# A change to a kernel

A Trainium2 kernel in raw Bass. Each change is traced through the code before it is run; then its result is given, and at the end why.

## The inputs

From the reference program:

~~~python
kernel_name = 'mk_recurrent_d2_jaxref_r8_5e4010'
~~~

The reference program's inputs, by name, type and shape:

~~~text
L0_attn_inputs: float32 [8, 1024, 128]
L0_attn_ln1_scale: float32 [128]
L0_attn_ln1_bias: float32 [128]
L0_attn_Wq: float32 [128, 16, 8]
L0_attn_bq: float32 [16, 8]
L0_attn_Wk: float32 [128, 16, 8]
L0_attn_bk: float32 [16, 8]
L0_attn_Wv: float32 [128, 16, 8]
L0_attn_bv: float32 [16, 8]
L0_attn_Wo: float32 [16, 8, 128]
L0_attn_bo: float32 [128]
L0_attn_ln2_scale: float32 [128]
L0_attn_ln2_bias: float32 [128]
L0_attn_W1: float32 [128, 512]
L0_attn_b1: float32 [512]
L0_attn_W2: float32 [512, 128]
L0_attn_b2: float32 [128]
L0_ffn_ln_gamma: float32 [128]
L0_ffn_ln_beta: float32 [128]
L0_ffn_abel_w: float32 [128, 128]
L0_ffn_abel_b: float32 [128]
L0_ffn_moe_gate_w: float32 [128, 8]
L0_ffn_moe_gate_b: float32 [8]
L0_ffn_ew1: float32 [8, 128, 256]
L0_ffn_eb1: float32 [8, 256]
L0_ffn_ew2: float32 [8, 256, 128]
L0_ffn_eb2: float32 [8, 128]
L0_ffn_gens: float32 [3, 128, 128]
L0_ffn_gc_w: float32 [256, 1]
L0_ffn_gc_b: float32 [1]
L1_attn_nu_log: float32 [32]
L1_attn_theta_log: float32 [32]
L1_attn_B_re: float32 [32, 128]
L1_attn_B_im: float32 [32, 128]
L1_attn_C_re: float32 [128, 32]
L1_attn_C_im: float32 [128, 32]
L1_attn_D_mat: float32 [128, 128]
L1_attn_W1: float32 [128, 512]
L1_attn_W2: float32 [512, 128]
L1_attn_res_logit: float32 []
L1_ffn_gate_w: float32 [128, 8]
L1_ffn_gate_b: float32 [8]
L1_ffn_rw1: float32 [8, 128, 256]
L1_ffn_rb1: float32 [8, 256]
L1_ffn_rw2: float32 [8, 128, 256]
L1_ffn_rb2: float32 [8, 256]
L1_ffn_rw3: float32 [8, 256, 128]
L1_ffn_rb3: float32 [8, 128]
L1_ffn_sw1: float32 [2, 128, 256]
L1_ffn_sb1: float32 [2, 256]
L1_ffn_sw2: float32 [2, 128, 256]
L1_ffn_sb2: float32 [2, 256]
L1_ffn_sw3: float32 [2, 256, 128]
L1_ffn_sb3: float32 [2, 128]
~~~

## The kernel

This version passes the check below. Parts that the changes do not touch are left out, as marked.

~~~python
from contextlib import ExitStack
import numpy as np
import concourse.bass as bass
from concourse import mybir
F32 = mybir.dt.float32
F32R = mybir.dt.float32r
I32 = mybir.dt.int32
ALU = mybir.AluOpType
ACT = mybir.ActivationFunctionType
AX = mybir.AxisListType
P = 128
B, S, D = 8, 1024, 128
T = S // P
NT = B * T
C = 512
NC = S // C
TC = C // P
E = 8
NS = 2
HC = 2
MC = 4
KEPS = 0.001
MAGIC = 12582912.0
HALF_PI_TURNS = 0.25
SETS = [[0, 1, 2, 3], [4, 5, 6, 7]]
NSETS = len(SETS)
NQ = 2 * NSETS
SET_OF = {b: h for h, bs in enumerate(SETS) for b in bs}
REGION = [len(bs) * S + C for bs in SETS]
ROWS_X = [E * r + (E - 1) * C for r in REGION]
NTILE = [2 * len(bs) * S // C + E - 1 for bs in SETS]
MAXT = max(NTILE)
PAIRS = [2 * len(bs) * S for bs in SETS]
ROWS_Y = [n + (2 * E - 1) * 2 * C for n in PAIRS]
TILES = [(q, t) for q in range(NQ) for t in range(NTILE[q % NSETS])]
BASE = [TILES.index((q, 0)) for q in range(NQ)]
XW = 130
YW = 129
GROUPS = [[0], [1], [2], [3], [4, 5], [6, 7]]
GROUP_OF = {b: g for g, bs in enumerate(GROUPS) for b in bs}
ZR = 3
XR = 3
ER = 3
RR = 4
HD, HE = 4, 4
NW_CHUNKS = 9
NEG, NGM = 7, 18
def tile_stage(kind, u):
    layer = TILES[u][0] // NSETS
    return {"X": f"X{layer}", "Eu": f"E{layer}u", "Ed": f"E{layer}d"}[kind], TILES[u]
EXPM_TERMS = 9
EXPM_SQUARINGS = 4
EXPM_STEPS = EXPM_TERMS + EXPM_SQUARINGS + 2
BANKS = {"FA": (1,), "FK": (1,), "FC": (1,), "FR": (1,), "EB": (1,), "ZT": (1,), "AG": (1, 1, 1), "RP": (1,), "RQ": (1,), "K": (1,), "V": (1,),
         "Q": (1,), "KS": (2,), "G": (1,), "QT": (1,), "O": (1,), "YT": (2,), "U0": (1,), "D0": (1,),
         "X0": (2,), "E0u": (1, 1), "E0d": (1, 1), "T3": (2,), "LG": (1,), "BU": (1,), "FO": (1,), "Y": (2,),
         "U1": (1,), "D1": (1,), "SU": (1, 1), "SD": (1,), "X1": (2,), "E1u": (1, 1, 1, 1), "E1d": (1,),
         "W2": (1, 1), "W3": (1, 1, 1, 1, 1)}
def banks_of(s, i):
    if s == "XP":
        return (1, 1) if EXPM_TERMS <= i[0] < EXPM_TERMS + EXPM_SQUARINGS else (1,)
    if s == "W":
        return (1,) if i[0] in (0, 1, 2) else ()
    return BANKS.get(s, ())
WORK = {"FA": "PE .8 DVE .5", "FK": "PE 2.5 DVE 1", "FC": "PE .8 DVE .4", "FR": "PE 1.2 DVE 1.2", "EB": "PE .5 DVE .2",
        "XF": "SP .1", "LN": "DVE 6.5 ACT 7.7", "ZT": "PE .5 ACT .6", "AG": "PE 1.9 DVE 2.2 ACT 1.1 SP .1", "AD": "DVE 2.5",
        "RA": "DVE 3", "RP": "PE .3 DVE 3.2 POOL 16", "TB": "DVE 3.5 SP 4", "WM": "DVE .2 ACT .3", "WN": "DVE .4",
        "K": "PE .9 DVE 2.1", "V": "PE .9 ACT 1.5", "Q": "PE .9 DVE 2.1", "KS": "PE 3.5 DVE .3 ACT .3", "DN": "DVE 5",
        "G": "PE .5 ACT .3", "QT": "PE .5 ACT .6", "O": "PE .9 DVE .7", "L2": "DVE 5.5 ACT 3.9 POOL 2.4", "XB": "SP 3",
        "YT": "PE .5 ACT .6 DVE .7", "U0": "PE .7 ACT .7", "D0": "PE 3.6 DVE .7",
        "LX": "SP 3", "LU": "SP 4", "LR": "SP 3", "X0": "PE .5 ACT .6 DVE 1", "E0u": "PE 1.4 ACT 1.4", "E0d": "PE 1.8 DVE .9 POOL 4",
        "X1": "PE .5 ACT .6 DVE 1", "E1u": "PE 2.8 ACT 1.4 DVE 1.5", "E1d": "PE 1.8 DVE .7 POOL 4",
        "W": "SP 4 ACT 1.1 DVE 1.2 SP 5", "XP": "PE .9 DVE .9", "W2": "SP 4 PE 1 ACT 1.2", "W3": "PE 1.8 ACT 1.6 DVE .9 SP 4",
        "EG": "DVE 2.6", "S5": "SP 4 DVE 11", "SN": "ACT 2", "GM": "DVE 2.6", "WL": "SP 12 DVE 1.5",
        "YL": "SP 7", "CA": "DVE .7 ACT .3", "CZ": "ACT 3.9", "CW": "DVE .5 ACT 3.1", "CS": "DVE 6.8 ACT 1.1", "CX": "DVE 2.5",
        "L3": "DVE 5.5 ACT 3.9", "T3": "PE .5 ACT 1.3 DVE .7", "LG": "PE 1.6 DVE .8 ACT .3", "LS": "DVE 4",
        "RQ": "PE .3 DVE 3.2 POOL 16", "BU": "PE .7 DVE .9", "FO": "PE .9 DVE 2.1", "Y": "PE 1.6 ACT .6 DVE .7",
        "SU": "PE 1.4 ACT .7 DVE .75", "SD": "PE 3.6 DVE .7 SP 3", "U1": "PE .7 ACT .6", "D1": "PE 3.6 DVE .7",
        "YF": "SP 9", "FS": "ACT 3.1 DVE 4", "FU": "ACT 1.1 DVE 2.5 SP 2"}
WORK = {s: list(zip(w.split()[::2], map(float, w.split()[1::2]))) for s, w in WORK.items()}
TABLE = {"AG": "gelu", "E0u": "gelu", "U0": "tanh", "U1": "tanh", "SU": "silu", "E1u": "silu", "CS": "silu", "FU": "silu",
         "LG": "exp", "SN": "silu"}
def chains():
    every = range(B)
    start = [("FA", (0,)), ("W", (0,)), ("FK", (0,)), ("FC", (0,)), ("FR", (0,)), ("EB", (0,)), ("XF", (0,))]
    norm = [s for g, bs in enumerate(GROUPS) for s in [("LN", (g,))] + [("ZT", (b, c)) for b in bs for c in range(NC)]]
    route = [s for g, bs in enumerate(GROUPS) for s in [("AG", (b,)) for b in bs] + [("RA", (g,)), ("RP", (g,))]]
    prep = [("W", (k,)) for k in range(1, 3)] + [("XP", (n,)) for n in range(EXPM_STEPS)]
    prep += [(s, (h,)) for h in range(2) for s in ("W2", "W3")]
    later = [("W", (k,)) for k in range(3, NW_CHUNKS)]
    att, mlp, comb, rank1, lru, mlp1, fin = [], [], [], [], [], [], []
    for b in every:
        att += [(s, (b, c)) for c in range(NC) for s in ("K", "V", "Q")] + [("XB", (b,)), ("KS", (b,)), ("DN", (b,)), ("G", (b,))]
        att += [(s, (b, c)) for s in ("QT", "O") for c in range(NC)] + [("L2", (b,))]
        mlp += [("YT", (b, c)) for c in range(NC)]
        mlp += [s for c in range(NC) for s in [("U0", (b, c, k)) for k in range(4)] + [("D0", (b, c))]]
        comb += [(s, (b,)) for s in ("CA", "CZ", "CW", "CS", "CX", "L3")] + [("T3", (b, c)) for c in range(NC)]
        rank1 += [("LG", (b,)), ("LS", (b,)), ("RQ", (b,))]
        lru += [("BU", (b, 0)), ("FO", (b, 0)), ("BU", (b, 1)), ("Y", (b, 0)), ("FO", (b, 1)), ("Y", (b, 1))]
        for c in range(NC):
            mlp1 += [("SU", (b, c, q)) for q in range(4)] + [("SD", (b, c))] + [("U1", (b, c, k)) for k in range(4)] + [("D1", (b, c))]
        fin += [("FS", (b,))] + ([("FU", (b - 1,))] if b else [])
    gammas = [("EG", (k,)) for k in range(NEG)] + [("S5", (0,)), ("SN", (0,))] + [("GM", (k,)) for k in range(NGM)]
    loads = [s for u, i in enumerate(TILES) for s in [("LX", i), ("LU", i), ("LR", i)]]
    return [(9, start), (6, norm), (7, route), (3, prep), (2, later), (1.5, att), (1, mlp), (0, gammas),
            (1, [("AD", (b,)) for b in every]), (0, [("XF", (q,)) for q in range(1, NQ)]),
            (8, [("TB", (q,)) for q in range(NQ)]), (0, [(s, (h,)) for h in range(NSETS) for s in ("WM", "WN")]),
            (5, [("LX", i) for i in TILES]), (5, [("LU", i) for i in TILES]), (5, [("LR", i) for i in TILES]),
            (2, [tile_stage("X", u) for u in range(len(TILES))]), (2, [tile_stage("Eu", u) for u in range(len(TILES))]),
            (2, [tile_stage("Ed", u) for u in range(len(TILES))]), (9, [("WL", (0,))]), (9, [("YL", (b,)) for b in every]),
            (5, comb), (6, rank1), (2, lru), (1, mlp1), (9, [("YF", (b,)) for b in every]), (4, fin + [("FU", (B - 1,))])]
def needs(s, i):
    b, c = i[0], i[-1]
    h = SET_OF.get(b, 0)
    u = TILES.index(i) if s in ("LX", "LU", "LR", "X0", "X1", "E0u", "E0d", "E1u", "E1d") else 0
    out = []
    if s == "FK" or s == "FC" or s == "FR":
        out = [("FA", (0,))]
    elif s == "LN":
        out = [("FR", (0,))] + [("RP", (GROUP_OF[k - ZR],)) for k in GROUPS[b] if k >= ZR]
    elif s == "ZT":
        out = [("LN", (GROUP_OF[b],))]
    elif s == "AG":
        out = [("ZT", (b, 1)), ("FR", (0,))] + ([("AD", (b - 2,))] if b >= 2 else [])
    elif s == "AD":
        out = [("AG", (b,))]
    elif s == "W" and b:
        out = [("W", (b - 1,))]
    elif s == "W2":
        out = [("XP", (EXPM_STEPS - 1,)), ("EB", (0,))]
    elif s == "TB":
        out = [("RP", (GROUP_OF[SETS[b][-1]],))] if b < NSETS else [("RQ", (SETS[b - NSETS][-1],))]
    elif s == "WM":
        out = [("RA", (GROUP_OF[SETS[b][-1]],))]
    elif s == "K":
        out = [("AG", (b,)), ("FC", (0,))]
    elif s == "L2" and b:
        out = [("YT", (b - 1, 1))]
    elif s == "YT":
        out = [("L2", (b,)), ("W", (0,))] + ([("U0", (b - 1, c, 3))] if b else [])
    elif s == "S5":
        out = [("RP", (len(GROUPS) - 1,))]
    elif s == "LX":
        out = [("TB", (b,)), ("XF", (b,)), ("W", (NW_CHUNKS - 1,)), ("W3", (1,))] + ([tile_stage("X", u - XR)] if u >= XR else [])
    elif s == "LU":
        out = [("LX", i)] + ([tile_stage("Eu", u - ER)] if u >= ER else [])
    elif s == "LR":
        out = [("LX", i)] + ([tile_stage("Ed", u - RR)] if u >= RR else [])
    elif s in ("X0", "X1"):
        out = [("LX", i)] + ([tile_stage("Eu", u - 2)] if u >= 2 else [])
    elif s in ("E0u", "E1u"):
        out = [("LU", i), ("LR", i), tile_stage("X", u)] + ([tile_stage("Ed", u - 2)] if u >= 2 else [])
    elif s in ("E0d", "E1d"):
        out = [tile_stage("Eu", u)] + ([tile_stage("Ed", u - 2)] if u >= 2 else [])
    elif s == "WL":
        out = [("D0", (B - 1, 1)), ("AD", (B - 1,)), ("SN", (0,))]
    elif s == "YL":
        out = [("WL", (0,)), ("E0d", (h, NTILE[h] - 1)), ("WN", (h,))] + ([("CS", (b - 1,))] if b else [])
    elif s == "CA":
        out = [("YL", (b,))]
    elif s == "L3":
        out = [("SN", (0,))] + ([("D1", (b - ZR, 1))] if b >= ZR else [])
    elif s == "T3" and b:
        out = [("LG", (b - 1,)), ("SU", (b - 1, c, 3)), ("Y", (b - 1, c))]
    elif s == "LG":
        out = [("T3", (b, 1)), ("RP", (len(GROUPS) - 1,))]
    elif s == "BU":
        out = [("T3", (b, c)), ("GM", (NGM - 1,))]
    elif s == "Y" and (b or c):
        out = [("U1", (b, 0, 3) if c else (b - 1, 1, 3))]
    elif s == "SU":
        out = [("T3", (b, i[1]))]
    elif s == "U1":
        out = [("Y", (b, i[1]))]
    elif s == "YF":
        out = [("D1", (B - 1, 1)), ("E1d", (NSETS + h, NTILE[h] - 1))] + ([("FS", (b - 2,))] if b >= 2 else [])
    elif s == "FS":
        out = [("YF", (b,))]
    return out
def schedule():
    left = [(w, list(c)) for w, c in chains()]
    free = {e: 0.0 for e in ("PE", "DVE", "ACT", "POOL", "SP")}
    care = {"PE": 1.0, "DVE": 1.0, "ACT": 0.6, "POOL": 0.1, "SP": 0.05}
    ends, banks, order, table = {}, [0.0] * 8, [], [None]
    def run(s, i, last):
        at = max([0.0] + [ends[n] for n in needs(s, i)] + ([last] if s in ("XP", "W") else []))
        if s == "LN":
            at = max(at, 20.0 + 3.0 * GROUPS[i[0]][-1])
        nb = len(banks_of(s, i))
        busy, lost, done = {}, 0.0, at
        for e, us in WORK[s]:
            if s in ("LN", "RP") and len(GROUPS[i[0]]) > 1:
                us *= 2 if s == "LN" or e == "POOL" else 1
            if e == "PE" and nb:
                done = max([done] + sorted(banks)[:nb][-1:])
            here = busy.get(e, free[e])
            go = max(done, here)
            lost += care[e] * max(0.0, go - here)
            if e == "ACT" and TABLE.get(s, table[0]) != table[0]:
                us += 1.3
                lost += care[e] * 1.3
            if e == "SP":
                busy[e], done = go + 0.1, go + 0.1 + us
            else:
                done = go + us
                busy[e] = done
                done += 0.15
        return lost, busy, done
    last = [0.0] * len(left)
    while any(c for _, c in left):
        best = None
        for n, (w, c) in enumerate(left):
            if c and all(k in ends for k in needs(*c[0])):
                lost, busy, done = run(*c[0], last[n])
                if best is None or lost - w < best[0]:
# ... lines 216 to 223 left out
        for _ in banks_of(s, i):
            banks.pop(0)
            banks.append(max(busy.get("DVE", 0.0), busy.get("ACT", 0.0)))
        order.append((s, i))
    return order
ORDER = schedule()
PLACE = {s: n for n, s in enumerate(ORDER)}
assert len(PLACE) == len(ORDER)
N = {}
TURN = {}
BANK = {}
FILLS, DRAINS = [0] * 8, [0] * 8
HIDDEN, HIDDEN_E = [], []
_seen, _turn = {}, 0
for _s, _i in ORDER:
    _seen[_s] = _seen.get(_s, 0) + 1
    N[_s, _i] = _seen[_s]
    if _s in ("RA", "RP", "LG", "RQ"):
        TURN[_s, _i] = _seen.get("RA" if _s in ("RA", "LG") else "RP", 0) + _seen.get("LG" if _s in ("RA", "LG") else "RQ", 0)
    for _j, _d in enumerate(banks_of(_s, _i)):
        _b = _turn % 8
# ... lines 245 to 247 left out
        DRAINS[_b] += _d
    _down = {"U0": "D0", "U1": "D1", "SU": "SD", "E0u": "E0d", "E1u": "E1d"}.get(_s)
    if _down:
        for _k in range(2 if _s[0] == "E" else 1):
            (HIDDEN_E if _s[0] == "E" else HIDDEN).append(((_s, _i, _k), (_down, _i[:2])))
SLOT, LAST_USE = {}, {}
# ... lines 254 to 259 left out
SPLIT_EXPERTS = {"E0": (), "E1": ()}
DOWN = {(kind, e): HC * (e + (E if kind == "E1" else 0)) for kind, n in (("E0", E), ("E1", E + NS)) for e in range(n)}
# ... lines 262 to 272 left out
NVEC = _n
ROWS_IN = {"bk": 0, "bv": 128, "gb0": 256, "gb1": 264, "bo": 272}
NROW_IN = 400
# ... lines 276 to 279 left out
CONST = {}
# ... lines 281 to 286 left out
NCONST = _n
W0UP, W0REST = 512, 2 * YW + YW + 2
W1UP, W1REST = 1024, 256 + 128 + 4
WREST = W0REST
# ... lines 291 to 294 left out
    def put(name, v):
        o, w = CONST[name]
        c[:, o:o + w] = v
# ... lines 298 to 319 left out
EXP_C = [1.9875691500E-4, 1.3981999507E-3, 8.3334519073E-3, 4.1665795894E-2, 1.6666665459E-1, 5.0000001201E-1]
def parts_of_inverse_two_pi(n):
    two_pi = 2 * 314159265358979323846264338327950288419716939937510582097494
    x = (10 ** 59 << 200) // two_pi
    out = []
    for _ in range(n):
        drop = x.bit_length() - 12
        part = (x >> drop) << drop
        out.append(float(part) * 2.0 ** -200)
        x -= part
    return out
def fused_kernel(nc, x, wpack, wdown, mats, vecs, rows, gates, ebias, gens, consts, fill_in, steps, out):
    with ExitStack() as ctx:
        def sb(name, shape, dt=F32, scope=ctx):
            return scope.enter_context(nc.sbuf_tensor(name, shape, dt))
        def sem(name):
            return ctx.enter_context(nc.semaphore(name))
        def scratch(name, shape):
            return nc.dram_tensor(name, shape, F32, kind="Internal").ap()
# ... lines 339 to 348 left out
        table = sb("table", [P, S])
        zp = sb("zp", [P, ZR, T, XW])
        xg = sb("xg", [P, XR, 4, XW])
        xhi, xlo = sb("xhi", [P, 2, C], F32R), sb("xlo", [P, 2, C], F32R)
# ... lines 353 to 394 left out
        rden = sb("rden", [P, P], scope=first)
        qT = sb("qT", [P, NC, C], scope=first)
        y2 = sb("y2", [P, T, P], scope=first)
        rin = y2[:].rearrange("p t n -> p (t n)")[:, 0:NROW_IN]
        yhi, ylo = sb("yhi", [P, NC, C], F32R, scope=first), sb("ylo", [P, NC, C], F32R, scope=first)
        first.close()
        wr = sb("wr", [P, 3584], F32R)
# ... lines 402 to 404 left out
        dense = ctx.enter_context(ExitStack())
        n3 = sb("n3", [P, NC, C], scope=dense)
        thi, tlo = sb("thi", [P, NC, C], F32R, scope=dense), sb("tlo", [P, NC, C], F32R, scope=dense)
        wb, vb = (sb(n, [P, C], scope=dense) for n in ("wb", "vb"))
        ghi, glo = sb("ghi", [P, C], F32R, scope=dense), sb("glo", [P, C], F32R, scope=dense)
        shs = sb("shs", [P, NC, TC, P], scope=dense)
        dense.close()
        yy2 = sb("yy2", [P, T, 2 * P])
        ain2, zr2 = sb("ain2", [P, T, P]), sb("zr2", [P, T, P])
        def flat(t):
            return t.rearrange("p a b -> p (a b)")
        def cst(name):
            o, w = CONST[name]
            return con[:, o:o + w]
        def col(name, k=0):
            return vec[:, VECS[name] + k:VECS[name] + k + 1]
# ... lines 421 to 442 left out
        ps = [ctx.enter_context(nc.psum_tensor(f"bank{n}", [P, C], F32)) for n in range(8)]
# ... lines 444 to 451 left out
        m_ready, slots_ready = sem("m_ready"), sem("slots_ready")
        xs_done = [sem(f"xs_done{k}") for k in range(ZR)]
        phik_ready, phiq_ready, dn_done = sem("phik_ready"), sem("phiq_ready"), sem("dn_done")
        l2_ready, y2_ready, b2_done = sem("l2_ready"), sem("y2_ready"), sem("b2_done")
# ... lines 456 to 469 left out
        wb_ready, vb_ready = sem("wb_ready"), sem("vb_ready")
        sh_out = [sem(f"sh_out{c}") for c in range(NC)]
        fy_scaled, fy_ready, fy_silu, fx_ready, stored = (sem(n) for n in ("fy_scaled", "fy_ready", "fy_silu", "fx_ready", "stored"))
        vector_step, pool_step, scalar_step = sem("vector_step"), sem("pool_step"), sem("scalar_step")
        def full(eng, s, i, j=0):
            b, f, _, _ = BANK[s, i, j]
            eng.wait_ge(filled[b], f)
            return ps[b], emptied[b]
        def done_on_pe(eng, s, i):
            full(eng, s, i, len(banks_of(s, i)) - 1)
        def read_out(eng, s, i, j=0):
            b, _, _, after = BANK[s, i, j]
            eng.wait_ge(emptied[b], after)
        def half_read(eng, s, i):
            b, _, before, _ = BANK[s, i, 0]
            eng.wait_ge(emptied[b], before + 1)
        def hidden_slot(s, i, k=0):
            return SLOT[s, i, k]
        def hidden_free(eng, s, i, k=0):
            if (s, i, k) in LAST_USE:
                done_on_pe(eng, *LAST_USE[s, i, k])
        def scatters_done(eng, n):
            if n >= ZR:
                eng.wait_ge(xs_done[n % ZR], 256 * (n // ZR))
        def all_scattered(eng, q):
            for k in range(ZR):
                eng.wait_ge(xs_done[k], 256 * len(range(k, B * (q // NSETS) + SETS[q % NSETS][-1] + 1, ZR)))
        def outputs_done(eng, q):
            for k in range(2):
                eng.wait_ge(ysd[k], 64 * len(range(k, BASE[q] + NTILE[q % NSETS], 2)))
        def tiles_of(b):
            return range(b * T, (b + 1) * T)
        def tiles_of_set(h):
            return slice(SETS[h][0] * T, (SETS[h][-1] + 1) * T)
        block = ctx.enter_context(nc.Block())
        @block.sync
        def _(sp):
# ... lines 507 to 554 left out
            def downs_in(h):
                if h == 0:
                    sp.wait_ge(expm_ready, EXPM_STEPS + 2)
                else:
                    done_on_pe(sp, "W2", (0,))
                sp.dma_start(w2raw.rearrange("p (k n) -> p k n", n=P), wdown[:, 8 * h:8 * h + 8, :]).then_inc(w2_in, 16)
            def downs_out(h):
                sp.wait_ge(w2_ready, h + 1)
                o = wrest0[4 * h:4 * h + 4].rearrange("e p w -> p e w")
                sp.dma_start(o[:, :, 0:2 * YW], ost.rearrange("p e k n -> p e (k n)")).then_inc(w2_out, 16)
                sp.dma_start(o[:, :, 2 * YW:3 * YW], rost).then_inc(w2_out, 16)
                if h:
                    sp.wait_ge(bias_col, 3)
                    o = wrest0.rearrange("e p w -> p e w")
                    sp.dma_start(o[:, :, 3 * YW:3 * YW + 2], ebc[:]).then_inc(w2_out, 16)
            def fill_tail(q):
                h = q % NSETS
                sp.dma_start(xs[q][E * REGION[h]:ROWS_X[h], :].rearrange("(e r) w -> e r w", r=C), fill_in[h, E:2 * E - 1])\
                    .then_inc(x_fill[q], 16)
            def blank_rows(q):
                h = q % NSETS
                sp.wait_ge(tab_ready, N["TB", (q,)])
                for e in range(E):
                    row = sp.value_load(fof[0:1, q, e:e + 1], min_val=0, max_val=E * REGION[h] - C)
                    sp.dma_start(xs[q][bass.ds(row, C), :], fill_in[h, e]).then_inc(x_fill[q], 16)
# ... lines 580 to 592 left out
            def load_ups(q, t):
                u = BASE[q] + t
                wup, nu = ((wup0, W0UP), (wup1, W1UP))[q // NSETS]
                if u == 0:
                    sp.wait_ge(raw_out, 32 * (NW_CHUNKS - 1))
                    sp.wait_ge(w2_out, 80)
                    sp.wait_ge(w3_out, 48)
                if u >= ER:
                    done_on_pe(sp, *tile_stage("Eu", u - ER))
                e = sp.value_load(tabi[0:1, q, 0, t:t + 1], min_val=0, max_val=E - 1)
                sp.dma_start(eup[:, u % ER, 0:nu].bitcast(F32),
                             wup[bass.ds(e, 1)].rearrange("a p w -> p (a w)")).then_inc(eup_in[u % ER], 16)
            def load_downs(q, t):
                u = BASE[q] + t
                wrest, nr = ((wrest0, W0REST), (wrest1, W1REST))[q // NSETS]
                if u >= RR:
                    s, i = tile_stage("Ed", u - RR)
                    read_out(sp, s, i, len(banks_of(s, i)) - 1)
                e = sp.value_load(tabi[0:1, q, 0, t:t + 1], min_val=0, max_val=E - 1)
                sp.dma_start(erest[:, u % RR, 0:nr],
                             wrest[bass.ds(e, 1)].rearrange("a p w -> p (a w)")).then_inc(erest_in[u % RR], 16)
            for s, i in ORDER:
                if s == "W":
                    prepared(i[0])
                elif s == "W2":
                    downs_in(i[0])
                elif s == "W3":
                    downs_out(i[0])
                elif s == "AG":
# ... lines 622 to 659 left out
                elif s == "SD":
                    b, c = i
                    read_out(sp, s, i)
                    sp.dma_start(shd[b][:, c * C:(c + 1) * C], shs[:, c].rearrange("p t n -> p (t n)")).then_inc(sh_out[c], 16)
                elif s == "YF":
                    b = i[0]
                    h = SET_OF[b]
                    if b == SETS[h][0]:
                        outputs_done(sp, NSETS + h)
                    if b == 0:
                        for c in range(NC):
                            sp.wait_ge(sh_out[c], 16 * B)
                        read_out(sp, "D1", (B - 1, 1))
                    if b >= 2:
                        sp.wait_ge(fy_ready, b - 1)
                    yt, at = ((yy[:, :, 0:2 * P], ain), (yy2[:], ain2))[b % 2]
                    sp.dma_start(yt, yv[NSETS + h][b - SETS[h][0]]).then_inc(yy_in[b % 2], 16)
                    sp.dma_start(flat(at[:]), shd[b]).then_inc(yy_in[b % 2], 16)
                elif s == "FU":
                    sp.wait_ge(fx_ready, N[s, i])
                    sp.dma_start(ov[i[0]], xz[:, i[0] * T:(i[0] + 1) * T, :]).then_inc(stored, 16)
            sp.wait_ge(stored, 16 * B)
        @block.gpsimd
        def _(pool):
            g = nc.gpsimd
            def scatter(layer, n, b):
                sli = (sli0, sli1)[layer]
                for c in range(2):
                    for k, t in enumerate(tiles_of(b)):
                        g.indirect_dma_start(xs[NSETS * layer + SET_OF[b]], bass.IndirectOffsetOnAxis(ap=sli[:, c, t:t + 1], axis=0),
                                             zp[:, n % ZR, k, :], None).then_inc(xs_done[n % ZR], 16)
            for s, i in ORDER:
                if s == "RP":
                    for b in GROUPS[i[0]]:
                        pool.wait_ge(slots_ready, TURN[s, i])
                        pool.wait_ge(zb_ready, b + 1)
                        scatter(0, b, b)
                elif s == "RQ":
                    b = i[0]
                    pool.wait_ge(slots_ready, TURN[s, i])
# ... lines 700 to 716 left out
        def _(pe):
            mm, tr = nc.tensor.matmul, nc.tensor.transpose
            def take(s, i, j=0):
                b, _, before, _ = BANK[s, i, j]
                if before:
                    pe.wait_ge(emptied[b], before)
                return ps[b]
            def fill(s, i, ins, j=0):
                ins.then_inc(filled[BANK[s, i, j][0]], 1)
            def three(bank, wh, wl, xh, xl, start=True, stop=True):
                mm(bank, wh, xh, start=start, stop=False)
                mm(bank, wh, xl, start=False, stop=False)
                return mm(bank, wl, xh, start=False, stop=stop)
            def blk(t, k):
                return t[:, k * P:(k + 1) * P]
            def down(bank, slots, w, n=P, tiles=range(4)):
                for o, j in enumerate(tiles):
                    for k, h in enumerate(slots):
                        ins = mm(bank[:, o * n:(o + 1) * n], hid[:, h, j * P:(j + 1) * P], w(k),
                                 start=(k == 0), stop=(k == len(slots) - 1))
                return ins
            pe.wait_ge(con_in, 48)
            pe.wait_ge(atw_in, 64)
            for s, i in ORDER:
# ... lines 741 to 759 left out
                elif s == "EB":
                    pe.wait_ge(late_in, 48)
                    fill(s, i, mm(take(s, i)[:, 0:E], ebr[0:E, 0, :], ident[0:E, 0:E], start=True, stop=True))
                elif s == "W" and i[0] < 3:
                    n, bias = ((4, "ln2b"), (8, "bet"), (8, "bet"))[i[0]]
                    bank = take(s, i)
# ... lines 766 to 768 left out
                    fill(s, i, ins)
                elif s == "XP":
                    n = i[0]
                    pe.wait_ge(expm_ready, n + 1)
# ... lines 773 to 792 left out
                    else:
                        fill(s, i, mm(bank[:, 0:YW], xp[:, 6, :], x2g, start=True, stop=True))
                elif s == "W2":
                    h = i[0]
                    pe.wait_ge(w2_in, 16 * (h + 1))
# ... lines 798 to 800 left out
                    for j in range(2):
# ... lines 802 to 804 left out
                        fill(s, i, ins, j)
                elif s == "W3":
                    h = i[0]
                    for j in range(2):
                        read_out(pe, "W2", i, j)
                    for j in range(3):
                        bank = take(s, i, j)
# ... lines 812 to 820 left out
                elif s == "ZT":
# ... lines 822 to 824 left out
                    for j in range(TC):
                        ins = tr(bank[:, j * P:(j + 1) * P], zp[:, b % ZR, c * TC + j, 0:P], ident)
                    fill(s, i, ins)
                elif s == "AG":
                    b = i[0]
                    if b == 0:
                        pe.wait_ge(scaled, 1)
                    for c in range(NC):
                        read_out(pe, "ZT", (b, c))
                    for j, (a, z) in enumerate(((0, 3), (3, 6), (6, 8))):
# ... lines 835 to 837 left out
                        fill(s, i, ins, j)
                elif s in ("RP", "RQ"):
                    w = 64 * len(GROUPS[i[0]]) if s == "RP" else 64
                    pe.wait_ge(m_ready, TURN[s, i])
# ... lines 842 to 853 left out
                elif s == "KS":
                    b = i[0]
                    pe.wait_ge(phik_ready, 2 * (b + 1))
                    for c in range(NC):
                        read_out(pe, "V", (b, c))
                    bank = take(s, i)
# ... lines 860 to 947 left out
                elif s == "WL":
                    pe.wait_ge(wl_in, 80)
                    pe.wait_ge(wl_ready, 1)
                elif s == "T3":
                    b, c = i
                    pe.wait_ge(z3_ready, b + 1)
                    bank = take(s, i)
                    for j in range(TC):
                        ins = tr(bank[:, j * P:(j + 1) * P], zp[:, (B + b) % ZR, c * TC + j, 0:P], ident)
                    fill(s, i, ins)
                elif s == "LG":
                    b = i[0]
                    for c in range(NC):
                        read_out(pe, "T3", (b, c))
                    bank = take(s, i)
                    for t in range(T):
# ... lines 964 to 966 left out
                elif s == "BU":
                    b, c = i
                    read_out(pe, "T3", (b, c))
                    fill(s, i, three(take(s, i)[:], bnh, bnl, thi[:, c, :], tlo[:, c, :]))
                elif s == "FO":
# ... lines 972 to 979 left out
                elif s == "U1":
                    b, c, k = i
                    read_out(pe, "Y", (b, c))
                    fill(s, i, three(take(s, i)[:], blk(m1h, k), blk(m1l, k), ghi[:], glo[:]))
                elif s == "D1":
                    b, c = i
                    for k in range(4):
                        read_out(pe, "U1", (b, c, k))
                    fill(s, i, down(take(s, i), [hidden_slot("U1", (b, c, k)) for k in range(4)], lambda k: m1d[:, k, :]))
                elif s == "SU":
                    b, c, q = i
                    read_out(pe, "T3", (b, c))
                    e, k = q // 2, q % 2
                    for m in range(2):
                        w = e * 4 + m * 2 + k
                        fill(s, i, three(take(s, i, m)[:], blk(suh, w), blk(sul, w), thi[:, c, :], tlo[:, c, :]), m)
                elif s == "SD":
                    b, c = i
                    for q in range(4):
                        read_out(pe, "SU", (b, c, q), 1)
                    fill(s, i, down(take(s, i), [hidden_slot("SU", (b, c, q)) for q in range(4)], lambda k: sud[:, k, :]))
        @block.scalar
        def _(act):
            a_ = nc.scalar.activation
            count = [0]
            def do(ins):
                count[0] += 1
                ins.then_inc(scalar_step, 1)
                act.wait_ge(scalar_step, count[0])
            act.wait_ge(con_in, 48)
            for s, i in ORDER:
                if s == "W":
# ... lines 1012 to 1021 left out
                    else:
                        a_(xhf[:, 0:n], raw[:, 0:n], ACT.Copy).then_inc(raw_hi, 1)
                elif s == "W2":
                    for j in range(2):
                        bank, empty = full(act, s, i, j)
                        if i[0]:
                            done_on_pe(act, "W3", (0,))
                        a_(w2tr[:, j * C:(j + 1) * C], bank[:], ACT.Copy).then_inc(empty, 1)
                elif s == "W3":
                    for j in range(3):
                        bank, empty = full(act, s, i, j)
                        if i[0] and j == 0:
                            act.wait_ge(w2_out, 32)
                        n = 3 if j < 2 else 2
                        o = ost.rearrange("p e k n -> p (e k) n")[:, 3 * j:3 * j + n, :]
                        a_(o, bank[:, 0:n * YW].rearrange("p (q n) -> p q n", n=YW), ACT.Copy).then_inc(empty, 1)
                elif s == "LN":
                    act.wait_ge(ln0_ready, N[s, i])
                    for b in GROUPS[i[0]]:
                        scatters_done(act, b)
                        for k, t in enumerate(tiles_of(b)):
                            ins = a_(zp[:, b % ZR, k, 0:P], res[:, t, :], ACT.Identity, scale=rv[:, 2, t:t + 1], bias=nm[:, 1, t:t + 1])
                        ins.then_inc(zb_ready, 1)
                        for t in tiles_of(b):
# ... lines 1046 to 1085 left out
                elif s == "L2":
                    b = i[0]
                    act.wait_ge(l2_ready, b + 1)
                    if b == 0:
                        act.wait_ge(fold_ready, 3)
                    for c in range(NC):
                        if b:
                            done_on_pe(act, "YT", (b - 1, c))
# ... lines 1094 to 1102 left out
                elif s == "U0":
                    b, c, k = i
                    if b == 0 and c == 0:
                        act.wait_ge(bias_col, 1)
                    bank, empty = full(act, s, i)
                    hidden_free(act, s, i)
                    a_(hid[:, hidden_slot(s, i), :], bank[:], ACT.Gelu_apprx_tanh, bias=b1c[:, k:k + 1]).then_inc(empty, 1)
                elif s == "SN":
                    act.wait_ge(turns_ready, 1)
                    a_(table[:], turns, ACT.Sin, scale=6.2831845).then_inc(sines_ready, 1)
# ... lines 1113 to 1133 left out
                elif s == "E1u":
                    u = BASE[i[0]] + i[1]
                    act.wait_ge(erest_in[u % RR], 16 * (u // RR + 1))
                    for k in range(2):
                        bank, empty = full(act, s, i, 2 * k)
                        hidden_free(act, s, i, k)
                        a_(hid[:, hidden_slot(s, i, k), :], bank[:], ACT.Silu, bias=erest[:, u % RR, 384 + k:385 + k]).then_inc(empty, 1)
                elif s == "CA":
                    b = i[0]
                    act.wait_ge(gl_ready, b + 1)
                    a_(gt[:, 1, :], gt[:, 0, :], ACT.Tanh, scale=0.5, bias=one[:, 72:73]).then_inc(gate_th, 1)
                elif s == "CZ":
                    b = i[0]
                    act.wait_ge(x_in[b], 32)
# ... lines 1148 to 1153 left out
                    ins.then_inc(zr_zn, 1)
                elif s == "CW":
                    b = i[0]
                    act.wait_ge(gate_ready, b + 1)
                    for k in range(T):
                        ins = a_(ain[:, k, :], ain[:, k, :], ACT.Identity, scale=gt[:, 3, k:k + 1])
                    ins.then_inc(a_scaled, 1)
                elif s == "CS":
                    act.wait_ge(f_ready, i[0] + 1)
                    a_(zr[:], zr[:], ACT.Silu).then_inc(f_silu, 1)
                elif s == "L3":
                    b = i[0]
                    act.wait_ge(l3_ready, b + 1)
                    n = B + b
                    scatters_done(act, n)
                    if b >= ZR:
                        for c in range(NC):
                            read_out(act, "D1", (b - ZR, c))
                    elif b == 0:
                        act.wait_ge(sines_ready, 1)
                    for k, t in enumerate(tiles_of(b)):
                        ins = a_(zp[:, n % ZR, k, 0:P], xz[:, t, :], ACT.Identity, scale=ra2[:, k:k + 1], bias=na2[:, k:k + 1])
                    ins.then_inc(z3_ready, 1)
                elif s == "T3":
                    b, c = i
                    bank, empty = full(act, s, i)
                    if b:
                        done_on_pe(act, "LG", (b - 1,))
                        done_on_pe(act, "SU", (b - 1, c, 3))
                        done_on_pe(act, "Y", (b - 1, c))
                    a_(n3[:, c, :], bank[:], ACT.Copy)
                    a_(thi[:, c, :], bank[:], ACT.Copy).then_inc(empty, 1)
                elif s == "LG":
                    b = i[0]
                    act.wait_ge(l1_shift, b + 1)
# ... lines 1189 to 1195 left out
                elif s == "U1":
                    bank, empty = full(act, s, i)
                    hidden_free(act, s, i)
                    a_(hid[:, hidden_slot(s, i), :], bank[:], ACT.Gelu_apprx_tanh).then_inc(empty, 1)
                elif s == "SU":
                    bank, empty = full(act, s, i)
                    hidden_free(act, s, i)
                    a_(hid[:, hidden_slot(s, i), :], bank[:], ACT.Silu, bias=col("sb1", i[2])).then_inc(empty, 1)
                elif s == "FS":
# ... lines 1205 to 1209 left out
                    ins.then_inc(fy_scaled, 1)
                elif s == "FU":
                    b = i[0]
                    act.wait_ge(fy_ready, b + 1)
# ... lines 1214 to 1216 left out
        def _(dve):
            v = nc.vector
            count = [0]
            def do(ins):
                count[0] += 1
                ins.then_inc(vector_step, 1)
                dve.wait_ge(vector_step, count[0])
            def rsqrt(y, a, t):
                do(v.tensor_scalar(y.bitcast(I32), a.bitcast(I32), -0.5, 1597463007.0, ALU.mult, ALU.add))
                for _ in range(3):
                    do(v.scalar_tensor_tensor(out=t, in0=y, scalar=-0.5, in1=y, op0=ALU.mult, op1=ALU.mult))
                    do(v.tensor_tensor(t, t, a, ALU.mult))
                    do(v.scalar_tensor_tensor(out=y, in0=t, scalar=1.5, in1=y, op0=ALU.add, op1=ALU.mult))
            def moments(src, t0, n):
                for k in range(n):
                    ins = v.bn_stats(st6[:, k, :], src[:, t0 + k, :])
                do(ins)
                v.memset(pause[:, 0:1], 0.0)
                for k in range(n):
                    ins = v.bn_aggr(mv[:, k, :], st6[:, k, :])
                do(ins)
            def per_expert(a, nt):
                return a.unsqueeze(2).to_broadcast([P, E, nt])
            def per_tile(a, nt):
                return a.unsqueeze(1).to_broadcast([P, E, nt])
            def te(a):
                return a.rearrange("p e t -> p t e")
            def et(a, nt):
                return a[:, 0:E * nt].rearrange("p (e t) -> p e t", t=nt)
# ... lines 1246 to 1262 left out
            def slots(s, i, layer, t0, nt, batches):
# ... lines 1264 to 1276 left out
                for q, bb in enumerate(batches):
                    n = B * layer + bb
                    scatters_done(dve, n)
                    v.tensor_scalar(zp[:, n % ZR, :, 128], cst("tok2"), 1.0, float(2 * S * (bb - SETS[SET_OF[bb]][0])), ALU.mult, ALU.add)
                    v.tensor_scalar(zp[:, n % ZR, :, 129], pk[:, 0, q * T:(q + 1) * T], -1.0, float(E), ALU.mult, ALU.add)
                sli = (sli0, sli1)[layer]
                v.tensor_copy(sli[:, :, t0:t0 + nt], slf[:, :, 0:nt]).then_inc(slots_ready, 1)
# ... lines 1284 to 1302 left out
            def one_(n, w=1):
                return one[:, n:n + w]
            def c_(n):
                return one[:, n:n + 1]
            def add(o, a, b):
                yield v.tensor_tensor(c_(o), c_(a), c_(b), ALU.add)
            def sub(o, a, b):
                yield v.tensor_tensor(c_(o), c_(a), c_(b), ALU.subtract)
            def mul(o, a, b):
                yield v.tensor_tensor(c_(o), c_(a), c_(b), ALU.mult)
            def lin(o, a, scale, shift=0.0):
                yield v.tensor_scalar(c_(o), c_(a), float(scale), float(shift), ALU.mult, ALU.add)
            U1, U2 = 10, 11
            def two_sum(s, e, a, b):
                yield from add(s, a, b)
                yield from sub(U1, s, a)
                yield from sub(U2, s, U1)
                yield from sub(U2, a, U2)
                yield from sub(U1, b, U1)
                yield from add(e, U2, U1)
            def cut(h, l, a):
                yield from lin(U1, a, 4097.0)
                yield from sub(l, U1, a)
                yield from sub(h, U1, l)
                yield from sub(l, a, h)
            def two_product(p, e, a, ah, al, b, bh, bl):
                yield from mul(p, a, b)
                yield from mul(U1, ah, bh)
                yield from sub(e, U1, p)
                for x, y in ((ah, bl), (al, bh), (al, bl)):
                    yield from mul(U1, x, y)
                    yield from add(e, e, U1)
            def constant(o, value):
                yield v.memset(c_(o), float(value))
            def near(value):
                hi = float(np.float32(value))
                return hi, float(value) - hi
            def top12(value):
                t = np.float32(np.float32(value) * np.float32(4097.0))
                hi = np.float32(t - np.float32(t - np.float32(value)))
                return float(hi), float(value) - float(hi)
            def gamma():
                H, L = 7, 8
# ... lines 1346 to 1358 left out
                RH, RL, RA, RB = 18, 19, 20, 21
                yield from two_sum(RH, RL, 16, 17)
                yield from cut(RA, RB, RH)
                ZH, ZL, ZA, ZB = 22, 23, 24, 25
# ... lines 1363 to 1367 left out
                WH, WL, WA, WB = 26, 27, 28, 29
# ... lines 1369 to 1398 left out
                COS, SIN, M = 35, 36, 3
                yield from add(COS, 17, 16)
                VH, VL, VA, VB = 37, 38, 39, 40
# ... lines 1402 to 1428 left out
                MX, MN, Y, Q = 41, 42, 43, 44
# ... lines 1430 to 1445 left out
                A, RS = 45, 46
# ... lines 1447 to 1473 left out
            def rounded(dst, src):
                yield v.tensor_scalar(dst, src, MAGIC, -MAGIC, ALU.add, ALU.add)
# ... lines 1476 to 1496 left out
            def eigenvalues():
# ... lines 1498 to 1505 left out
                NP_ = 6
# ... lines 1507 to 1518 left out
            def turn_table():
                A_, B_ = turns, turns_
                yield v.tensor_scalar(A_, steps_, one_(7), None, ALU.mult)
                yield from rounded(B_, A_)
                yield v.tensor_tensor(A_, A_, B_, ALU.subtract)
                yield v.tensor_scalar(B_, steps_, one_(8), cst("turn"), ALU.mult, ALU.add)
                yield v.tensor_tensor(A_, A_, B_, ALU.add)
                yield from rounded(B_, A_)
            def played(steps_left, n):
                for _ in range(n):
                    ins = next(steps_left, None)
                    if ins is None:
                        return
                    do(ins)
            lam_steps, gamma_steps = eigenvalues(), gamma()
            def eye(k):
                return ident.rearrange("p (a n) -> p a n", a=1).to_broadcast([P, k, P])
            expm_n = [0]
            def expm_step(ins):
                expm_n[0] += 1
                ins.then_inc(expm_ready, 1)
                dve.wait_ge(expm_ready, expm_n[0])
# ... lines 1541 to 1571 left out
            for s, i in ORDER:
# ... lines 1573 to 1602 left out
                elif s == "W":
# ... lines 1604 to 1614 left out
                    if k < 3:
# ... lines 1616 to 1624 left out
                        v.memset(pause[:, 2:3], 0.0).then_inc(bias_col, 1)
                elif s == "XP":
                    if i[0] == 0:
                        dve.wait_ge(late_in, 48)
# ... lines 1629 to 1632 left out
                    if i[0] == EXPM_STEPS - 1:
                        expm_step(v.memset(pause[:, 1:2], 0.0))
                elif s == "W3":
                    h = i[0]
                    for j in range(2):
                        bank, empty = full(dve, s, i, 3 + j)
                        if h and j == 0:
                            dve.wait_ge(w2_out, 32)
                        v.tensor_copy(rost[:, 2 * j:2 * j + 2, :], bank[:, 0:2 * YW].rearrange("p (q n) -> p q n", n=YW))\
# ... lines 1642 to 1942 left out
def kernel(**inputs):
# ... lines 1944 to 1947 left out
    def m(name):
        return a[name]
    def cat(parts, axis=0):
        return _np.ascontiguousarray(_np.concatenate(parts, axis=axis))
    def up(w):
        return _np.transpose(w, (1, 0, 2)).reshape(P, -1, P)
    def down(w):
        return _np.transpose(w.reshape(-1, P, D), (1, 0, 2))
    def cols(v):
        return v.reshape(-1, P).T
    def every(v):
        return _np.broadcast_to(v.reshape(1, -1), (P, v.size))
    gc = m("L0_ffn_gc_w").reshape(2, D)
# ... lines 1961 to 1989 left out
    args = [nc.dram_tensor(k, v.shape, F32, kind="ExternalInput").ap() for k, v in arrays.items()]
    args.append(nc.dram_tensor("y_out", (B, S, D), F32, kind="ExternalOutput").ap())
# ... lines 1992 to 1995 left out
~~~

## The check

Each version is built for the chip and then run in the instruction-level simulator with its race detector on. The run must end, and the outputs must be finite and agree with the reference within bounds. A version can fail by a data race, a semaphore race, a deadlock, NaN or inf, wrong values, a read of memory that it has not written, or a refusal by the build. The simulator fills memory that was never written with NaN and refuses most reads of bytes that still belong to an earlier tile.

## Change 1, to the kernel above

~~~diff
--- before.py
+++ after.py
@@ -70,7 +70,7 @@
         "YT": "PE .5 ACT .6 DVE .7", "U0": "PE .7 ACT .7", "D0": "PE 3.6 DVE .7",
         "LX": "SP 3", "LU": "SP 4", "LR": "SP 3", "X0": "PE .5 ACT .6 DVE 1", "E0u": "PE 1.4 ACT 1.4", "E0d": "PE 1.8 DVE .9 POOL 4",
         "X1": "PE .5 ACT .6 DVE 1", "E1u": "PE 2.8 ACT 1.4 DVE 1.5", "E1d": "PE 1.8 DVE .7 POOL 4",
-        "W": "SP 4 ACT 1.1 DVE 1.2 SP 5", "XP": "PE .9 DVE .9", "W2": "SP 4 PE 1 ACT 1.2", "W3": "PE 1.8 ACT 1.6 DVE .9 SP 4",
+        "W": "SP 6 ACT 1.1 DVE 1.2 SP 8", "XP": "PE .9 DVE .9", "W2": "SP 4 PE 1 ACT 1.2", "W3": "PE 1.8 ACT 1.6 DVE .9 SP 4",
         "EG": "DVE 2.6", "S5": "SP 4 DVE 11", "SN": "ACT 2", "GM": "DVE 2.6", "WL": "SP 12 DVE 1.5",
         "YL": "SP 7", "CA": "DVE .7 ACT .3", "CZ": "ACT 3.9", "CW": "DVE .5 ACT 3.1", "CS": "DVE 6.8 ACT 1.1", "CX": "DVE 2.5",
         "L3": "DVE 5.5 ACT 3.9", "T3": "PE .5 ACT 1.3 DVE .7", "LG": "PE 1.6 DVE .8 ACT .3", "LS": "DVE 4",
@@ -94,7 +94,7 @@
         att += [(s, (b, c)) for s in ("QT", "O") for c in range(NC)] + [("L2", (b,))]
         mlp += [("YT", (b, c)) for c in range(NC)]
         mlp += [s for c in range(NC) for s in [("U0", (b, c, k)) for k in range(4)] + [("D0", (b, c))]]
-        comb += [(s, (b,)) for s in ("CA", "CZ", "CW", "CS", "CX", "L3")] + [("T3", (b, c)) for c in range(NC)]
+        comb += [(s, (b,)) for s in ("CA", "CZ", "CW", "CS", "CX", "L3")]
         rank1 += [("LG", (b,)), ("LS", (b,)), ("RQ", (b,))]
         lru += [("BU", (b, 0)), ("FO", (b, 0)), ("BU", (b, 1)), ("Y", (b, 0)), ("FO", (b, 1)), ("Y", (b, 1))]
         for c in range(NC):
@@ -108,7 +108,7 @@
             (5, [("LX", i) for i in TILES]), (5, [("LU", i) for i in TILES]), (5, [("LR", i) for i in TILES]),
             (2, [tile_stage("X", u) for u in range(len(TILES))]), (2, [tile_stage("Eu", u) for u in range(len(TILES))]),
             (2, [tile_stage("Ed", u) for u in range(len(TILES))]), (9, [("WL", (0,))]), (9, [("YL", (b,)) for b in every]),
-            (5, comb), (6, rank1), (2, lru), (1, mlp1), (9, [("YF", (b,)) for b in every]), (4, fin + [("FU", (B - 1,))])]
+            (5, comb), (5, [("T3", (b, c)) for b in every for c in range(NC)]), (6, rank1), (2, lru), (1, mlp1), (9, [("YF", (b,)) for b in every]), (4, fin + [("FU", (B - 1,))])]
 def needs(s, i):
     b, c = i[0], i[-1]
     h = SET_OF.get(b, 0)
@@ -160,8 +160,8 @@
         out = [("YL", (b,))]
     elif s == "L3":
         out = [("SN", (0,))] + ([("D1", (b - ZR, 1))] if b >= ZR else [])
-    elif s == "T3" and b:
-        out = [("LG", (b - 1,)), ("SU", (b - 1, c, 3)), ("Y", (b - 1, c))]
+    elif s == "T3":
+        out = [("L3", (b,))] + ([("LG", (b - 1,)), ("SU", (b - 1, c, 3)), ("Y", (b - 1, c))] if b else [])
     elif s == "LG":
         out = [("T3", (b, 1)), ("RP", (len(GROUPS) - 1,))]
     elif s == "BU":
~~~

### Trace

1. Hunks in order.
 - `WORK["W"]`: the two SP costs go from 4 and 5 to 6 and 8. No buffer is named; `ORDER` may move, and with it `BANK`.
 - `comb` loses its `T3` entries.
 - `chains()` gains a weight 5 chain of the sixteen `T3` stages, in order of b, then c.
 - `needs("T3")` names `("L3", (b,))` for every b, and keeps LG, SU and Y of b-1 for b > 0.
 The engine code is untouched. The affected places are `zp`, `z3_ready`, `ra2`/`na2`, `n3`/`thi`/`tlo`, and the bank rotation.

2. Can the scheduler get stuck? The old order had L3(b) before T3(b,0) in one chain, so it satisfies the new edge and every other chain. The graph of chains and needs is therefore acyclic, and some head is always ready. Each stage still occurs once: `len(PLACE) == len(ORDER)` holds, and T3 gives 8*2 = 16 entries.

3. Does the W cost break a table or a loop? The string splits into four pairs, and `run` walks them as before. With `busy.get(e, free[e])`, a second SP part is legal. The cost only biases the choice. W(k) needs W(k-1), LX still needs W(8) and W3(1), and `load_ups` waits for `raw_out` 32*8 = 256. The body of `prepared` is left out, so its buffer reuse cannot be checked here.

4. What can now happen: L3(b+1) may stand before T3(b,0), since comb no longer contains T3. Does it overwrite the normalised tile that T3 is to transpose? T3 reads `zp[:, (B + b) % ZR, ...]`. For b=0 the slot is 8%3 = 2; b=1 gives 0; b=2 gives 1; b=3 gives 2 again. L3(3) needs D1(0,1), and ACT executes `read_out(act, "D1", (b - ZR, c))` for both halves. D1(0,c) waits on U1, U1 waits on Y, and Y is reached through the BU work that reads T3's `thi`. T3(0) has been transposed before then. For b=7, slot 0, D1(4,1) guards in the same way. L3 can lead by at most the three slots.

5. Is the previous scatter out of the slot finished? `scatters_done(act, n)` waits 256*(n//3) on `xs_done[n%3]`. n=8 needs 512 on slot 2, supplied by batches 2 and 5. n=9 needs 768, from 0, 3 and 6; n=11 needs 768 on slot 2, including RQ(0). Each batch has 2*8 scatters of 16, thus 256.

6. Can that wait deadlock, with L3(3) placed before RQ(0)? L3(3) needs D1(0,1), the last stage of b = 0 in the weight 1 `mlp1`. LG(0) needs only T3(0,1) and RP, at weight 6. No printed need forces RQ(0) before L3(3), nor did the old chain force it. If only LS and RQ were late, their printed PE and POOL stages would not pass through ACT. LG late would matter, because its ACT part would queue behind the blocked L3. T3(1) needs LG(0), but L3(3) does not. The weights make this remote; part of `schedule` is left out, so the order is not proven.

7. Did DVE T3(b) hide an order that protects `ra2` and `na2`? ACT L3(b) reads them as `scale` and `bias`. T3's bank became full only after `z3_ready`, so DVE formerly met that order there. Without T3 in between, DVE passes CA, CW and CS of b+1 before L3(b+1). ACT posts `f_silu` on CS(b+1), behind L3(b) in its queue, and the Trainium skill (PSUM page) states that ScalarE queues are strict FIFO. DVE's CS and CX bodies are not printed; the silu handshake is the evident link, and CX must consume its result.

8. What about `zr`, `gt` and `ain` when comb advances? CZ(b+1) of ACT follows L3(b), and L3(b) has `act.wait_ge(l3_ready, b + 1)`. DVE raises that after CX(b), so the order is kept without T3. YL(b+1) still needs CS(b).

9. Can T3 overwrite `n3` or `thi` early? ACT still waits `done_on_pe` for LG(b-1), SU(b-1,c,3) and Y(b-1,c) before both copies. The T3 chain keeps b in order. The first T3(0,0) follows L3(0), hence CA, YL and WL, by which time D0(7,1) and AD(7) are past the first-layer buffers aliased by `dense`.

10. Is a count now ambiguous? `z3_ready` rises only on ACT, once per L3 in order. PE T3(b) waits b+1; a count of b+2 merely means that a later tile in another slot is ready. No clear or second incrementer appears.

11. Do banks shift unsafely? `BANK` is rebuilt from the new order, and `take` waits for `emptied` up to `before`. T3 still has two drains, ACT and DVE. `SLOT` and `LAST_USE` are rebuilt too.

12. Weighing: the riskiest new access is L3(b+1) on DVE rewriting `ra2`/`na2` after ACT's L3(b), closed by the CS silu handshake; the slot reuse is closed by `read_out` of D1. An ordering accident between L3(b) and LG(b-3) remains possible but improbable. The forecast is a pass.

Verdict before the run: it passes the check (chance of passing: 77 in 100).

### Result

The version deadlocked.

~~~text
DeadlockException: Deadlock detected!
simulate(): machine quiescent with 21 timeline(s) still parked — deadlock:
  Core 0: PL waits for DVE, DVE waits for ACT, ACT waits for PL.
  Core 0: PL is stuck at I-5994 (EventSemaphore, just before kernel.py:689): sl
~~~

## Trying a fix

The message closes a cycle: Pool waits for DVE, DVE for ACT, ACT for Pool. Its text is cut at "sl", likely `slots_ready`; 5994 and 689 belong to Pool, and the batch is not shown. Step 6 asks the right question, but the old chain did force the order: L3(3) followed T3(2), which needs LG(1), which follows RQ(0) in `rank1`. Taking T3 out of `comb` lost that. L3(3) has n = 11 and `scatters_done` wants 768 on `xs_done[2]`; batches 2 and 5 give 512, RQ(0) the rest. If L3(3) precedes RQ(0), DVE likely meets an ACT result queued behind L3 before it raises `slots_ready`. L3(b) must follow RQ(b-3). `needs` can say so, as LN does with RP; dropping the wait would expose `zp`.

~~~diff
--- before.py
+++ after.py
@@ -160,5 +160,5 @@
         out = [("YL", (b,))]
     elif s == "L3":
-        out = [("SN", (0,))] + ([("D1", (b - ZR, 1))] if b >= ZR else [])
+        out = [("SN", (0,))] + ([("D1", (b - ZR, 1)), ("RQ", (b - ZR,))] if b >= ZR else [])
     elif s == "T3":
         out = [("L3", (b,))] + ([("LG", (b - 1,)), ("SU", (b - 1, c, 3)), ("Y", (b - 1, c))] if b else [])
~~~

RQ(b-3) now stands before L3(b) on every engine, so ACT waits only for scatters whose DVE work is already ahead of it. The old order satisfies this edge, so the scheduler cannot get stuck, and no space changes. L3(0) to L3(2) rest on RP, which SN reaches through S5. The risk is another order that T3 in `comb` silently supplied, such as a race on `ra2` or in the unprinted DVE bodies, which the deadlock could have hidden. Chance of passing: 84 in 100.

The patched version passed the check.

The run confirms that placing RQ(b-3) before L3(b) removes the deadlock, and no second fault appears. The edge can move `ORDER`, so the counts in `BANK` can differ, being rebuilt from it; what stays is the rule that makes them; the patched version was not run on a chip. It does not show which batch or which ACT result closed the ring: that part guesses at left-out lines. The patch cures the fault. It gives up only L3(b) ahead of RQ(b-3); the `T3` chain and the W costs stay, untested alone.

## Why change 1 failed

The deciding rule comes from the code: every engine walks `ORDER`, so a wait fed by a stage placed later hangs when that stage's work needs something that the waiting engine does after the wait. Before the change the `T3` entries of `comb`, with their need of LG and with `rank1`, placed RQ(b-3) before L3(b). A chip would likely hang too (not run): the debugging page of the Trainium skill lists unsatisfiable semaphore waits as a cause of hangs, and its PSUM page makes ScalarE and VectorE queues strict FIFO.

The trace in hindsight. Step 6 asked the right question and closed it wrongly with "nor did the old chain force it." Walking the old `comb`, the T3 needs and `rank1` backward from L3(3) would have shown a guarantee being removed.

The same step took a late RQ to be harmless because its PE and POOL stages do not pass through ACT. RQ also has a DVE part, `"PE .3 DVE 3.2 POOL 16"`, and POOL waits for `slots_ready`. DVE works in `ORDER`, so any stage between L3 and RQ that needs ACT can block it. Calling the order remote because of weights was no closure.

Step 2's acyclic graph covers the listed needs and chains only, not `scatters_done`. Step 12 named LG(b-3) where RQ(b-3) feeds the wait; through `rank1` the patched version orders LG(b-3) before L3(b) as well. Step 7 closed on an unprinted DVE body. The counts in step 5 are right.

To carry over. When a stage is moved out of a chain that builds a static issue order for several engines, take each semaphore wait of the stages that it used to hold back, here `scatters_done` in L3. Check that the stage which feeds it is still forced earlier by the remaining chains and needs, not merely favoured by weights, or that nothing this stage depends on comes after the wait on the waiting engine.
